# Start of the two-lane (row-tiled) matmul phase: order of the opening slots, their evidence products, and the lead of the lower lane

A Trainium2 kernel in raw Bass, reviewed for correctness before it was run.

## The reference

~~~python
import numpy as np
import jax
import jax.numpy as jnp
def _softmax(x, axis=-1):
    return jax.nn.softmax(x, axis=axis)
def _gelu(x):
    return jax.nn.gelu(x, approximate=True)
def _silu(x):
    return jax.nn.silu(x)
def _sigmoid(x):
    return jax.nn.sigmoid(x)
def _layernorm(x, axis=-1, eps=1e-05):
    m = jnp.mean(x, axis=axis, keepdims=True)
    v = jnp.var(x, axis=axis, keepdims=True)
    return (x - m) / jnp.sqrt(v + eps)
def _scatter_add(tgt, idx, src, axis=0):
    return tgt.at[idx].add(src)
def _segment_sum(src, seg, n):
    return jax.ops.segment_sum(src, seg, n)
kernel_name = 'mk_pixart_seq_d1_seqx_r4_8f379d'
def setup_inputs(seed: int=0):
    np.random.seed(seed)
    _w = jnp.asarray
    def _rec_inputs():
        import jax
        import jax.numpy as jnp
        _rk = jax.random.key(seed)
        x = -0.0003929 + 0.9999 * jax.random.normal(jax.random.fold_in(_rk, 1), (8, 512, 256), jnp.float32)
        _lenS = 512 - jax.random.randint(jax.random.fold_in(_rk, 7), (8,), 0, max(1, 512 // 4) + 1, jnp.int32)
        _lenS2 = 64 - jax.random.randint(jax.random.fold_in(_rk, 8), (8,), 0, max(1, 64 // 4) + 1, jnp.int32)
        cond_1024 = 0.00782532 + 1.00527 * jax.random.normal(jax.random.fold_in(_rk, 11), (8, 256), jnp.float32)
        _ctx_1024P = jax.random.normal(jax.random.fold_in(_rk, 12), (8, 16, 256), jnp.float32)
        _ctx_1024c = jax.random.dirichlet(jax.random.fold_in(_rk, 512), 0.3 * jnp.ones((16,), jnp.float32), (8, 64))
        _ctx_1024t = jnp.einsum('bsk,bkd->bsd', _ctx_1024c, _ctx_1024P)
        _ctx_1024t = _ctx_1024t * jax.lax.rsqrt(jnp.mean(jnp.square(_ctx_1024t)) + 1e-12) * 0.953939
        ctx_1024 = -0.000761806 + 0.999296 * (_ctx_1024t + 0.3 * jax.random.normal(jax.random.fold_in(_rk, 612), (8, 64, 256), jnp.float32))
        return (x, cond_1024, ctx_1024)
    x, cond_1024, ctx_1024 = _rec_inputs()
    def _L0_xcond_setup():
        import jax, jax.numpy as jnp
        import numpy as np
        H = 256
        RH = 2 * H
        E = 3
        B, T, P = (8, 512, 64)
        LN_EPS = 1e-05
        def _layer_norm(x, gamma, beta):
            mu = jnp.mean(x, axis=-1, keepdims=True)
            var = jnp.mean(jnp.square(x - mu), axis=-1, keepdims=True)
            return (x - mu) * jax.lax.rsqrt(var + LN_EPS) * gamma + beta
        key = jax.random.key(seed)
        ks = jax.random.split(key, 24)
        s = lambda fan_in: 1.0 / np.sqrt(fan_in)
        inp = {'mix_hidden_states': jax.random.normal(ks[0], (B, T, H), jnp.float32), 'global_anchor': jax.random.normal(ks[1], (B, H), jnp.float32), 'prototype_bank': jax.random.normal(ks[2], (B, P, H), jnp.float32), 'ln_gamma': jnp.ones((H,), jnp.float32), 'ln_beta': jnp.zeros((H,), jnp.float32), 'Wq': jax.random.normal(ks[3], (H, H), jnp.float32) * s(H), 'Wk': jax.random.normal(ks[4], (H, H), jnp.float32) * s(H), 'Wv': jax.random.normal(ks[5], (H, H), jnp.float32) * s(H), 'router_W': jax.random.normal(ks[6], (3 * H, E), jnp.float32) * s(3 * H), 'router_b': jnp.zeros((E,), jnp.float32), 'e_w1': jax.random.normal(ks[7], (E, 3 * H, RH), jnp.float32) * s(3 * H), 'e_b1': jnp.zeros((E, RH), jnp.float32), 'e_w2': jax.random.normal(ks[8], (E, RH, H), jnp.float32) * s(RH), 'e_b2': jnp.zeros((E, H), jnp.float32), 'gate_w1': jax.random.normal(ks[9], (3 * H, H), jnp.float32) * s(3 * H), 'gate_b1': jnp.zeros((H,), jnp.float32), 'gate_w2': jax.random.normal(ks[10], (H, H), jnp.float32) * s(H), 'gate_b2': jnp.zeros((H,), jnp.float32), 'out_w': jax.random.normal(ks[11], (H, H), jnp.float32) * s(H), 'out_b': jnp.zeros((H,), jnp.float32)}
        return inp
    _L0_xcond_all = _L0_xcond_setup()
    _L0_xcond_in = {k: v for k, v in _L0_xcond_all.items() if k in ('ln_gamma', 'ln_beta', 'Wq', 'Wk', 'Wv', 'router_W', 'router_b', 'e_w1', 'e_b1', 'e_w2', 'e_b2', 'gate_w1', 'gate_b1', 'gate_w2', 'gate_b2', 'out_w', 'out_b')}
    del _L0_xcond_all
    return {'x': x, 'cond_1024': cond_1024, 'ctx_1024': ctx_1024, 'L0_xcond_ln_gamma': _L0_xcond_in['ln_gamma'], 'L0_xcond_ln_beta': _L0_xcond_in['ln_beta'], 'L0_xcond_Wq': _L0_xcond_in['Wq'], 'L0_xcond_Wk': _L0_xcond_in['Wk'], 'L0_xcond_Wv': _L0_xcond_in['Wv'], 'L0_xcond_router_W': _L0_xcond_in['router_W'], 'L0_xcond_router_b': _L0_xcond_in['router_b'], 'L0_xcond_e_w1': _L0_xcond_in['e_w1'], 'L0_xcond_e_b1': _L0_xcond_in['e_b1'], 'L0_xcond_e_w2': _L0_xcond_in['e_w2'], 'L0_xcond_e_b2': _L0_xcond_in['e_b2'], 'L0_xcond_gate_w1': _L0_xcond_in['gate_w1'], 'L0_xcond_gate_b1': _L0_xcond_in['gate_b1'], 'L0_xcond_gate_w2': _L0_xcond_in['gate_w2'], 'L0_xcond_gate_b2': _L0_xcond_in['gate_b2'], 'L0_xcond_out_w': _L0_xcond_in['out_w'], 'L0_xcond_out_b': _L0_xcond_in['out_b']}
def reference(x, cond_1024, ctx_1024, L0_xcond_ln_gamma, L0_xcond_ln_beta, L0_xcond_Wq, L0_xcond_Wk, L0_xcond_Wv, L0_xcond_router_W, L0_xcond_router_b, L0_xcond_e_w1, L0_xcond_e_b1, L0_xcond_e_w2, L0_xcond_e_b2, L0_xcond_gate_w1, L0_xcond_gate_b1, L0_xcond_gate_w2, L0_xcond_gate_b2, L0_xcond_out_w, L0_xcond_out_b):
    import jax
    import jax.numpy as jnp
    def _L0_xcond_ref(mix_hidden_states, global_anchor, prototype_bank, ln_gamma, ln_beta, Wq, Wk, Wv, router_W, router_b, e_w1, e_b1, e_w2, e_b2, gate_w1, gate_b1, gate_w2, gate_b2, out_w, out_b):
        import jax, jax.numpy as jnp
        import numpy as np
        H = 256
        RH = 2 * H
        E = 3
        B, T, P = (8, 512, 64)
        LN_EPS = 1e-05
        def _layer_norm(x, gamma, beta):
            mu = jnp.mean(x, axis=-1, keepdims=True)
            var = jnp.mean(jnp.square(x - mu), axis=-1, keepdims=True)
            return (x - mu) * jax.lax.rsqrt(var + LN_EPS) * gamma + beta
        x = mix_hidden_states
        nx = _layer_norm(x, ln_gamma, ln_beta)
        q = nx @ Wq
        k = prototype_bank @ Wk
        v = prototype_bank @ Wv
        scores = jnp.einsum('bth,bph->btp', q, k) * H ** (-0.5)
        weights = jax.nn.softmax(scores, axis=-1)
        evidence = jnp.einsum('btp,bph->bth', weights, v)
        anchor = jnp.broadcast_to(global_anchor[:, None, :], nx.shape)
        combined = jnp.concatenate([nx, evidence, anchor], axis=-1)
        router_logits = combined @ router_W + router_b
        router_probs = jax.nn.softmax(router_logits, axis=-1)
        h = jax.nn.silu(jnp.einsum('btc,ecr->bter', combined, e_w1) + e_b1)
        expert_out = jnp.einsum('bter,erh->bteh', h, e_w2) + e_b2
        routed = jnp.sum(expert_out * router_probs[..., None], axis=-2)
        g = jax.nn.sigmoid(jax.nn.silu(combined @ gate_w1 + gate_b1) @ gate_w2 + gate_b2)
        refined_delta = g * (routed @ out_w + out_b)
        return x + refined_delta
    x = _L0_xcond_ref(x, cond_1024, ctx_1024, L0_xcond_ln_gamma, L0_xcond_ln_beta, L0_xcond_Wq, L0_xcond_Wk, L0_xcond_Wv, L0_xcond_router_W, L0_xcond_router_b, L0_xcond_e_w1, L0_xcond_e_b1, L0_xcond_e_w2, L0_xcond_e_b2, L0_xcond_gate_w1, L0_xcond_gate_b1, L0_xcond_gate_w2, L0_xcond_gate_b2, L0_xcond_out_w, L0_xcond_out_b)
    return x
_drawn_inputs = setup_inputs
def setup_inputs(seed=0):
    import zlib
    import numpy as np
    out = dict(_drawn_inputs(seed))
    spreads = {'L0_xcond_ln_gamma': (1.0, 0.2),
     'L0_xcond_ln_beta': (0.0, 0.622),
     'L0_xcond_router_b': (0.0, 0.8),
     'L0_xcond_e_b1': (0.0, 0.41),
     'L0_xcond_e_b2': (0.0, 0.1),
     'L0_xcond_gate_b1': (0.0, 0.8),
     'L0_xcond_gate_b2': (0.0, 0.8),
     'L0_xcond_out_b': (0.0, 0.1)}
    factors = {}
    for name, (base, spread) in spreads.items():
        noise = np.random.default_rng([zlib.crc32(name.encode()), seed]).standard_normal(out[name].shape)
        drawn = base * np.exp(spread * noise) if base else spread * noise
        out[name] = jnp.asarray(drawn.astype(out[name].dtype))
    for name, factor in factors.items():
        out[name] = (out[name] * factor).astype(out[name].dtype)
    return out
~~~

## The kernel before

This version passed the check below.

Parts that the change does not touch are left out, as marked.

~~~python
from contextlib import ExitStack
import concourse.bass as bass
from concourse import mybir
F32 = mybir.dt.float32
F32R = mybir.dt.float32r
ALU = mybir.AluOpType
ACT = mybir.ActivationFunctionType
AX_X = mybir.AxisListType.X
PART = 128
LN_EPS = 1e-05
SPLIT_PASSES = ((0, 0), (0, 1), (1, 0))
HI, LO = 0, 1
def build(nc, x, cond, ctx, ln_gamma, ln_beta, Wq, Wk, Wv, router_W, router_b,
          e_w1, e_b1, e_w2, e_b2, gate_w1, gate_b1, gate_w2, gate_b2, out_w, out_b, out):
    B, T, H = x.shape
    NP = ctx.shape[1]
    E, _, R = e_w1.shape
    KC = H // PART
    NT = T // PART
    GB = H // PART
    EB = R // PART
    NB = GB + E * EB
    NCOL = NB * PART
    RP = 4
    TURN0 = 1
    NPAIR = B // 2
    STACK0 = 3
    assert 2 * NP == PART and B * NP == 512 and T == 512 and KC == 2
    FIRST = [0] + [GB + EB * e for e in range(E)]
    COUNT = [GB] + [EB] * E
    COLS = [slice(f * PART, (f + n) * PART) for f, n in zip(FIRST, COUNT)]
    NG = 1 + E
    GROUP_OF = [g for g in range(NG) for _ in range(COUNT[g])]
    FIRST_NORM = (2, 3)
    NORM_SLOTS = ((8, 13), (7, 9)) + (B - 2) * ((4, 8),)
    SUM_SLOTS = ((), (10, 12)) + (B - 2) * ((9, 10),)
    QUADS = 4
    QROWS = PART // QUADS
    assert QUADS * KC * QROWS == H
    LAG = 2
    SLOTS = B * NB
    EARLY = 2
    LANES0 = 2 * NB
    LANE_LAG = LAG + 1
    BEHIND = 11
    HALF = PART // 2
    es = ExitStack()
    with es:
        def sb(name, shape, dt=F32):
            return es.enter_context(nc.sbuf_tensor(name, shape, dt))
        def sem(name):
            return es.enter_context(nc.semaphore(name))
        NJ = T // QROWS
        HRING = 3
        SC = NP + 2 * RP
        VGAP = 16
        VCOL = VGAP + NCOL
        ROUTER = slice(GB * PART, GB * PART + RP)
        VCOLS = [slice(0, ROUTER.stop)] + [slice(VGAP + c.start, VGAP + c.stop) for c in COLS[1:]]
        VDST = [COLS[0]] + VCOLS[1:]
        NROWS = NB + 4 * KC + E * KC + B * KC
        ident = sb("ident", [PART, PART])
        ones8 = sb("ones8", [8, PART])
        zb = sb("zb", [PART, NB, B])
        cols = sb("cols", [PART, NROWS])
        part_red = sb("part_red", [NP, 2, NJ])
        whole_red = sb("whole_red", [NP, 2, NJ])
        w1n = sb("w1n", [PART, 2, KC, NCOL], F32R)
        w2 = sb("w2", [PART, 2, E * EB, H], F32R)
        gw2 = sb("gw2", [PART, 2, GB, H], F32R)
        vw = sb("vw", [PART, 2, NCOL], F32R)
        nx = sb("nx", [PART, 2, 2, KC, T], F32R)
        h = sb("h", [PART, HRING, 2, T], F32R)
        wT = sb("wT", [PART, 2, T], F32R)
        hf = sb("hf", [PART, 2, T])
        nxf = sb("nxf", [PART, KC, T])
# ... lines 77 to 88 left out
        CT = 32
        first_use = ExitStack()
        qkr = first_use.enter_context(nc.sbuf_tensor("qkr", [PART, 2, KC, STACK0, SC], F32R))
        z_rows = first_use.enter_context(nc.sbuf_tensor("z_rows", [PART, PART], F32))
        cond_cols = first_use.enter_context(nc.sbuf_tensor("cond_cols", [PART, KC, CT], F32))
        first_use.close()
        wTx = sb("wTx", [PART, 2, T], F32R)
        fill = sb("fill", [PART, 32])
        ve = sb("ve", [PART, NT])
# ... lines 98 to 100 left out
        xq_blocks = xq[:, :, :].rearrange("p j (k a) -> p k j a", k=KC)
        warm = h[:, HRING - 1, LO, 0:2 * PART]
        nxf_blocks = nxf[:, :, :].rearrange("p k (j b) -> p k j b", b=QROWS)
        soft_blocks = soft[:, :].rearrange("p (j a) -> p j a", a=QROWS)
# ... lines 105 to 109 left out
        RK = 3 * KC
# ... lines 111 to 114 left out
        C_COND = C_B2 + E * KC
        C_GB2 = C_COND + B * KC
        C_OUTB = C_GB2 + KC
# ... lines 118 to 135 left out
        rdiff_dram = nc.dram_tensor("rdiff_dram", [E - 1, H], F32, kind="Internal").ap()
        xhat_dram = nc.dram_tensor("xhat_dram", [T, H], F32, kind="Internal").ap()
        prob_dram = nc.dram_tensor("prob_dram", [RP, T], F32, kind="Internal").ap()
        WORK = 5120 + 8
        gap = sb("gap", [PART, 8])
        raw = ExitStack()
        w1v = raw.enter_context(nc.sbuf_tensor("w1v", [PART, KC, VCOL], F32))
        vT = raw.enter_context(nc.sbuf_tensor("vT", [PART, KC, B * NP], F32))
        STAGES = 3
        stage = raw.enter_context(nc.sbuf_tensor("stage", [PART, STAGES, KC, 512], F32))
        work = raw.enter_context(nc.sbuf_tensor("work", [PART, WORK], F32))
# ... lines 147 to 167 left out
        HI_STAGE = (None, 2, 0, 1)
        stage_hi = sb("stage_hi", [PART, STAGES, KC, 512], F32R)
        kept = sb("kept", [PART, 3584])
        VGATE = VCOLS[0].stop
        HIGHS = KC * VGATE + KC * (B * NP - PART)
# ... lines 173 to 176 left out
        VREST = KC * (B * NP - PART)
# ... lines 178 to 180 left out
        VSPLITS = ("w1v1", "w1v3", "w1v2", "w1v0", "vT")
        VSPLIT = {n: i + 1 for i, n in enumerate(VSPLITS)}
        bank = [es.enter_context(nc.psum_tensor(f"bank{i}", [PART, 512], F32)) for i in range(8)]
        GT_BANK = (4, 6)
        PAIR_BANK = (7, 7, 7, 7)
        LANE_PAIR_BANK = 6
        FIRST_PAIR_BANK = (4, 3, 7, 7)
        B2_BANK = 6
        ZBIAS_BANK = (2, 5, 7, 7)
        def pair_bank(pair, g):
            return FIRST_PAIR_BANK[g] if pair == 0 else PAIR_BANK[g] if pair == 1 else LANE_PAIR_BANK
        ZB, AB, MB = (0, 1, 2), (3, 4, 5), (6, 7)
        SUMS = (AB[1], MB[1], AB[0], AB[2])
        LAST_BANKS = (AB[0], AB[2], AB[1], MB[1])
        def sum_bank(u):
            return SUMS[u % 4] if u >= 2 * NG * (LANES0 // NB) else AB[u % 3]
        assert (2 * (NG * B - 1)) % 4 == 2
        s_x = sem("s_x")
# ... lines 199 to 201 left out
        s_rows, s_eb2, s_wk, s_wq, s_wv = (sem(n) for n in ("s_rows", "s_eb2", "s_wk", "s_wq", "s_wv"))
        s_ctx = [sem(f"s_ctx{n}") for n in range(2)]
        s_wr, s_ow, s_owq, s_gw2 = (sem(n) for n in ("s_wr", "s_ow", "s_owq", "s_gw2"))
        s_w1v = [sem(f"s_w1v{c}") for c in range(NG)]
        s_stage = [sem(f"s_stage{i}") for i in range(STAGES)]
        s_dup = [sem(f"s_dup{c}") for c in range(NG)]
        s_out = sem("s_out")
        s_pool0 = sem("s_pool0")
        s_prep = sem("s_prep")
        s_warm = sem("s_warm")
        s_pv = sem("s_pv")
        s_pa = sem("s_pa")
        s_w1hi, s_w1lo = sem("s_w1hi"), sem("s_w1lo")
        s_gwhi, s_gwlo = sem("s_gwhi"), sem("s_gwlo")
        s_zbc, s_zcp, s_zbt = sem("s_zbc"), sem("s_zcp"), sem("s_zbt")
        s_zb = sem("s_zb")
        s_b2p, s_b2o = sem("s_b2p"), sem("s_b2o")
        s_vwp, s_phi, s_plo = sem("s_vwp"), sem("s_phi"), sem("s_plo")
        s_vhi, s_vlo = sem("s_vhi"), sem("s_vlo")
        s_ewT, s_ehi, s_elo = sem("s_ewT"), sem("s_ehi"), sem("s_elo")
        s_owhi, s_owlo = sem("s_owhi"), sem("s_owlo")
        s_fold, s_fhi, s_flo = sem("s_fold"), sem("s_fhi"), sem("s_flo")
        s_ve, s_rstd, s_xhat = sem("s_ve"), sem("s_rstd"), sem("s_xhat")
        s_xT, s_nf, s_nhi, s_nlo = sem("s_xT"), sem("s_nf"), sem("s_nhi"), sem("s_nlo")
        s_sc, s_d, s_e, s_wc, s_whi, s_wT = (sem(n) for n in ("s_sc", "s_d", "s_e", "s_wc", "s_whi", "s_wT"))
        s_vr, s_lg, s_lgq, s_d3, s_e3, s_ph = (sem(n) for n in ("s_vr", "s_lg", "s_lgq", "s_d3", "s_e3", "s_ph"))
        s_sclow = sem("s_sclow")
        s_wTx = sem("s_wTx")
        s_zlow, s_alow, s_sclo, s_lglo, s_vwlo, s_w2a = (sem(n) for n in (
            "s_zlow", "s_alow", "s_sclo", "s_lglo", "s_vwlo", "s_w2a"))
        s_betas, s_rg, s_rgw, s_rload = (sem(n) for n in ("s_betas", "s_rg", "s_rgw", "s_rload"))
        s_rsum = sem("s_rsum")
        s_z = sem("s_z")
        s_h = sem("s_h")
        s_hlo = sem("s_hlo")
        s_w2f = sem("s_w2f")
        s_w2 = sem("s_w2")
        s_acc = sem("s_acc")
        s_comb = sem("s_comb")
        s_tg = sem("s_tg")
        s_gate, s_tgp, s_pair, s_base, s_tgq = (sem(n) for n in ("s_gate", "s_tgp", "s_pair", "s_base", "s_tgq"))
        s_y, s_yq = sem("s_y"), sem("s_yq")
        s_o = sem("s_o")
        s_vc = sem("s_vc")
        blk = es.enter_context(nc.Block())
        staged = [("n", 0), ("c", 0), ("n", 1), ("c", 1), ("w2", 0), ("n", 2), ("c", 2), ("w2", 1),
                  ("n", 3), ("c", 3), ("w2", 2)]
        assert NG == 4
        def stage_of(kind, g):
            u = staged.index((kind, g))
            transfers = sum(1 if k == "c" else QUADS for k, _ in staged[u % STAGES:u + 1:STAGES])
            return u % STAGES, (s_stage[u % STAGES], 16 * transfers)
        FIRST_PLAN = {0: ["b2o","ewT0"], 1: ["zt1"], 2: ["b2+","rm_+"], 3: ["owhi","fold0","owlo","ewt1","shi2"], 4: ["zb2","zc2","px_","ehi1","slo2+","elo1+","pr_"], 5: ["zt2","za2"], 6: ["rb","ewt2","fold1","split3","ehi2","elo2+"], 7: ["xt","vwp3"], 8: ["fold2","nx","vsplit1"], 9: ["zb3","zc3","sc+","vsplit3"], 10: ["zt3","za3","vsplit2"], 11: ["ex+", "wg"], 12: ["whi+"], 13: ["wlo+"]}
        SECOND_PLAN = {0: ["lg_+"], 1: ["px_+"], 2: ["pr_", "vsplit0"], 3: ["vsplit4"], 4: ["nx"], 6: ["vwp0", "sc+"], 7: ["vwp1+"], 8: ["ex", "wg"], 9: ["vwp2+"], 10: ["wlo"], 11: ["whi", "vwp3"], 12: ["lg+"], 13: ["pr", "wtx"]}
        THIRD_PLAN = {0: ["px_"], 2: ["nx"], 3: ["rs"], 5: ["sc"], 6: ["wg"], 7: ["ex", "wlo"], 8: ["whi"], 9: ["wtx"],
                      11: ["lg"], 12: ["pr", "px+"]}
        EVEN_PLAN = {1: ["vwe3"], 2: ["nx"], 3: ["rs"], 5: ["sc"], 6: ["wg"], 7: ["ex", "wlo"], 8: ["whi"], 9: ["wtx"],
                     11: ["lg"], 12: ["pr", "px+"]}
        ODD_PLAN = {1: ["vwp0"], 2: ["nx"], 3: ["vwp1", "rs"], 5: ["sc"], 6: ["wg"], 7: ["ex", "wlo"], 8: ["whi"],
                    9: ["vwp2", "wtx"], 12: ["lg"], 13: ["pr", "px+"]}
        PLANS = (FIRST_PLAN, SECOND_PLAN, THIRD_PLAN)
        PE_STEPS = ("sc", "lg", "vwp", "vwe", "b2", "fold", "zb", "zt")
        def plan(engine, b, j, when):
            nxt = b + 1
            at = PLANS[b] if b < len(PLANS) else ODD_PLAN if b % 2 == 1 else EVEN_PLAN
            steps = []
            for now in at.get(j, ()) if nxt < B else ():
                inner = now.endswith("+")
                now = now.rstrip("+")
                name = now.rstrip("0123456789")
                n = int(now[len(name):] or 0)
                if now in ("b2", "b2o"):
                    name, n = now, 0
                of = b if name.endswith("_") else nxt
                name = name.rstrip("_")
                args, pre, post = {
                    "nx": ((nxt,), {"act": ["nx_hi"], "dve": ["nx_lo"]}, {}),
                    "sc": ((nxt,), {"act": ["score_low"]} if nxt >= STACK0 else {}, {"dve": ["score_max"]}),
                    "ex": ((nxt,), {"act": ["exp"]}, {}),
# ... lines 281 to 313 left out
                else:
# ... lines 315 to 317 left out
                    steps += [(f, *args) for f in post.get(engine, []) if when == late]
            if when == "post" and engine == "act" and j == GB + LAG - 1:
                steps.append(("gate_tanh", b))
            if when == "post" and engine == "act" and j == GB + LAG + 1:
                steps.append(("gate_factor", b))
            sums = []
# ... lines 324 to 341 left out
        PREP = {n: i + 1 for i, n in enumerate(
            ("wkT", "wqT", "pT0", "gT0", "pT1", "gT1", "qk0", "cols", "qk1", "vT0", "vT1", "lb", "lb_bc"))}
        PV = {n: i + 1 for i, n in enumerate(("wkT", "pT0", "pT1", "cols", "qk0", "qk1", "lb", "lb_bc"))}
        PA = {n: i + 1 for i, n in enumerate(("wqT", "pT0", "gT0", "pT1", "gT1", "qk0", "qk1", "vT0", "vT1"))}
# ... lines 346 to 349 left out
        def quad_rows(v):
            if len(v.shape) == 2:
                return v.rearrange("(q k a) n -> k q a n", k=KC, a=QROWS)
            return v.rearrange("(q k a) -> k q a", k=KC, a=QROWS)
# ... lines 354 to 362 left out
        ROW_LOADS = len(small) + 2
# ... lines 364 to 402 left out
        def _(sp):
# ... lines 404 to 423 left out
            def load_p(b):
# ... lines 425 to 430 left out
                sp.dma_start(p_bc12[:, :, :].rearrange("p e t -> p (e t)"),
                             prob_dram[1:E].rearrange("e t -> (e t)").partition_broadcast(PART)).then_inc(s_pbc, 16)
            def first_layer(g, part):
                w = gate_w1 if g == 0 else e_w1[g - 1]
                return w[part * H:(part + 1) * H, :]
# ... lines 436 to 462 left out
            def load_vw(b, g):
                sp.wait_ge(s_plo, NG * (b // 2) + g + 1)
                sp.wait_ge(s_phi, NG * (b // 2) + g + 1)
                if b >= 1:
                    sp.wait_ge(s_z, NB * (b - 1) + FIRST[g] + COUNT[g])
                r = NP * (b % 2)
                for half in range(2):
                    sp.dma_start(vw[NP * half:NP * (half + 1), :, COLS[g]].bitcast(F32),
                                 vw_pair[r:r + NP, :, VDST[g]].bitcast(F32))\
                      .then_inc(s_dup[g], 16)
                if g == 0:
                    if b >= 1:
# ... lines 475 to 550 left out
        ew = [nx[:, 1, part, :, :] for part in (HI, LO)]
        def summed(s):
            b, j = divmod(s, NB)
            return s + 1 - (NG * b + GROUP_OF[j])
        def h_tile(s, part):
            return h[:, s % HRING, part, :]
        last_w2 = nxf[:, 0, 0:H]
        @blk.tensor
        def _(pe):
            readers = {}
            def take(i, last_reader=None):
# ... lines 562 to 564 left out
                return bank[i]
            def split_product(dst, pairs, first=True, last=True):
                n = len(pairs) * len(SPLIT_PASSES)
                i = 0
# ... lines 569 to 601 left out
            def logits(b):
                pe.wait_ge(s_wT, b + 1)
                pe.wait_ge(s_vr, 32 * (b + 1))
                pe.matmul(bank[MB[0]][0:SC, :], vr[:, :], wT[:, b % 2, :], start=b >= STACK0, stop=True,
                          skip_group_check=True).then_inc(s_lg, 1)
            def pair_product(pair, g):
                pe.wait_ge(s_w1v[g], 16)
# ... lines 609 to 762 left out
            def first_layer_nx(s):
# ... lines 764 to 773 left out
                dst = (bank[ZB[s % 3]] if s >= 3 else take(ZB[s % 3]))[:, :]
                block = slice(j * PART, (j + 1) * PART)
                split_product(dst, [(lambda part, k=k: w1n[:, part, k, block],
                                     lambda part, k=k: nx[:, b % 2, part, k, :]) for k in range(KC)], last=False)
            def first_layer_evidence(s):
                b, j = divmod(s, NB)
                g = GROUP_OF[j]
                if j == 0:
                    pe.wait_ge(s_wT, b + 1)
                if j == FIRST[g]:
                    pe.wait_ge(s_dup[g], 32 * (b + 1))
                for part in (HI, LO):
                    mm = pe.matmul(bank[ZB[s % 3]][:, :], vw[:, part, j * PART:(j + 1) * PART],
                                   wT[:, b % 2, :], start=False, stop=part == LO)
                mm.then_inc(s_z, 1)
            def second_half(s, m):
                b, j = divmod(s, NB)
                g = GROUP_OF[j]
                c = j - FIRST[g]
                place = sum_bank(2 * (NG * b + g) + m)
                if c == 0:
                    take(place, (s_tg, 2 * b + m + 1) if g == 0 else (s_comb, 2 * (E * b + g - 1) + m + 1))
                half = slice(m * PART, (m + 1) * PART)
                for i, (w, a) in enumerate(SPLIT_PASSES):
                    lhs = gw2[:, w, c, half] if g == 0 else w2[:, w, j - GB, half]
                    mm = pe.matmul(bank[place][:, :], lhs, h_tile(s, a), start=c == 0 and i == 0,
                                   stop=c == COUNT[g] - 1 and i == 2, skip_group_check=True)
                return mm
            def second_layer(s):
                b, j = divmod(s, NB)
                g = GROUP_OF[j]
                c = j - FIRST[g]
                pe.wait_ge(s_hlo, s + 1)
                if b == 0 and g == 0 and c == 0:
                    pe.wait_ge(s_gwhi, GB)
# ... lines 809 to 818 left out
                else:
                    mm.then_inc(s_w2, 1)
            def last_group():
                for p, place in enumerate(LAST_BANKS):
                    m, i = divmod(p, 2)
                    half = slice(m * PART, (m + 1) * PART)
                    tokens = slice(i * T // 2, (i + 1) * T // 2)
                    o = take(place)[:, tokens]
                    for s in range(SLOTS - EB, SLOTS - 1):
                        pe.wait_ge(s_h, 2 * (s + 1))
                        for n, (w, a) in enumerate(((HI, HI), (LO, HI), (HI, LO))):
                            if a == LO:
                                pe.wait_ge(s_hlo, s + 1)
                            pe.matmul(o, w2[:, w, s - (B - 1) * NB - GB, half], h_tile(s, a)[:, tokens],
                                      start=s == SLOTS - EB and n == 0, stop=False)
                    pe.wait_ge(s_w2f, 1)
                    pe.wait_ge(s_h, 2 * SLOTS - 1)
                    pe.matmul(o, last_w2[:, half], hf[:, (SLOTS - 1) % 2, tokens], start=False, stop=True)\
                      .then_inc(s_acc, 1)
            below, above = slice(0, HALF), slice(HALF, PART)
            def half_scores(b, rows):
                dst = take(MB[0], (s_d, b + 1)) if rows is below else bank[MB[0]]
                if rows is above:
                    pe.wait_ge(s_sclo, b - STACK0 + 1)
                for part, ready in ((HI, s_nhi), (LO, s_nlo)):
                    for k in range(KC):
                        if rows is below:
                            pe.wait_ge(ready, KC * b + k + 1)
                        done = rows is above and part == LO and k == KC - 1
                        mm = pe.matmul(dst[0:2 * NP, :], qk_pair[rows, k, b - STACK0, :, :].rearrange("p a n -> p (a n)"),
                                       nx[rows, b % 2, part, k, :], start=rows is below and part == HI and k == 0,
                                       stop=done, skip_group_check=True)
                        if rows is below and part == LO and k == KC - 1:
                            mm.then_inc(s_sclo, 1)
                        if done:
                            mm.then_inc(s_sc, 1)
                        yield
            def half_logits(b, rows):
                if rows is below:
                    pe.wait_ge(s_wT, b + 1)
                    pe.wait_ge(s_vr, 32 * (b + 1))
                    take(MB[0], (s_lgq, b + 1))
                else:
                    pe.wait_ge(s_lglo, b - STACK0 + 1)
                mm = pe.matmul(bank[MB[0]][0:SC, :], vr[rows, :], wT[rows, b % 2, :], start=rows is below,
                               stop=rows is above, skip_group_check=True)
                mm.then_inc(s_lglo if rows is below else s_lg, 1)
                yield
            def half_pair(pair, g, rows):
                place = LANE_PAIR_BANK
                if rows is below:
                    take(place, (s_plo, NG * pair + g + 1))
                else:
                    pe.wait_ge(s_vwlo, NG * (pair - 2) + g + 1)
                n = VCOLS[g].stop - VCOLS[g].start
                first = (pair - 1) * PART
                v = (vT_hi[rows, :, first:first + PART], vT_lo[rows, :, PART + first:2 * PART + first])
                w = (w1v_hi[g][rows, :, :], w1v_lo[rows, :, VCOLS[g]])
                for k in range(KC):
                    for i, (a, c) in enumerate(SPLIT_PASSES):
                        done = rows is above and k == KC - 1 and i == 2
                        mm = pe.matmul(bank[place][:, 0:n], v[a][:, k, :], w[c][:, k, :],
                                       start=rows is below and k == 0 and i == 0, stop=done, skip_group_check=True)
                        if rows is below and k == KC - 1 and i == 2:
                            mm.then_inc(s_vwlo, 1)
                        if done:
                            mm.then_inc(s_vwp, 1)
                        yield
            half_steps = {"sc": half_scores, "lg": half_logits, "vwp": half_pair, "vwe": half_pair}
            def half_plan(b, j, rows):
                for name, *args in plan("pe", b, j, "pre"):
                    yield from half_steps[name](*args, rows)
            def half_nx(s, rows, passes):
                b, j = divmod(s, NB)
                if rows is below and j == 0:
                    pe.wait_ge(s_nlo, KC * (b + 1))
                    pe.wait_ge(s_nhi, KC * (b + 1))
                block = slice(j * PART, (j + 1) * PART)
                for i in passes:
                    k, (a, c) = i // 3, SPLIT_PASSES[i % 3]
                    if rows is above and i == 0:
                        pe.wait_ge(s_zlow, s - LANES0 + 1)
                    if rows is below and i == 0:
                        pe.wait_ge(s_h, 2 * (s - 2) - (s - 3 >= LANES0))
                    pe.matmul(bank[ZB[s % 3]][:, :], w1n[rows, a, k, block], nx[rows, b % 2, c, k, :],
                              start=rows is below and i == 0, stop=False, skip_group_check=True)
                    yield
            def half_evidence(s, rows):
                b, j = divmod(s, NB)
                g = GROUP_OF[j]
                if rows is below:
                    if j == 0:
                        pe.wait_ge(s_wT, b + 1)
                    if j == 1:
                        pe.wait_ge(s_wTx, b - 1)
                    if j == FIRST[g]:
                        pe.wait_ge(s_dup[g], 32 * (b + 1))
                moving = (wT, wTx)[j % 2]
                high = rows is (below, above)[j % 2]
                for part in (HI, LO) if high else (HI,):
                    done = part == (LO if high else HI)
                    mm = pe.matmul(bank[ZB[s % 3]][:, :], vw[rows, part, j * PART:(j + 1) * PART], moving[rows, b % 2, :],
                                   start=False, stop=done and rows is above, skip_group_check=True)
                    if done:
                        mm.then_inc(s_zlow if rows is below else s_z, 1)
                    yield
            def half_second(s, m, rows):
                b, j = divmod(s, NB)
                g = GROUP_OF[j]
                c = j - FIRST[g]
                place = sum_bank(2 * (NG * b + g) + m)
                if rows is below:
                    pe.wait_ge(s_hlo, s + 1)
                    if c == 0:
                        take(place, (s_tg, 2 * b + m + 1) if g == 0 else (s_comb, 2 * (E * b + g - 1) + m + 1))
                    elif m == 0 and s - 1 >= LANES0 - LAG:
                        pe.wait_ge(s_w2a, summed(s - 1) - summed(LANES0 - LANE_LAG))
                    else:
                        pe.wait_ge(s_w2, summed(s - 1))
                else:
                    pe.wait_ge(s_alow, KC * (s - LANES0 + LAG) + m + 1)
                half = slice(m * PART, (m + 1) * PART)
                for i, (w, a) in enumerate(SPLIT_PASSES):
                    lhs = gw2[rows, w, c, half] if g == 0 else w2[rows, w, j - GB, half]
                    mm = pe.matmul(bank[place][:, :], lhs, h_tile(s, a)[rows, :], start=rows is below and c == 0 and i == 0,
                                   stop=rows is above and c == COUNT[g] - 1 and i == 2, skip_group_check=True)
                    if rows is below and i == 2:
                        mm.then_inc(s_alow, 1)
                    elif i == 2:
                        mm.then_inc(s_acc if c == COUNT[g] - 1 else s_w2a if m == 0 else s_w2, 1)
                    yield
            def lower():
                for s in range(LANES0, SLOTS):
                    yield from half_plan(*divmod(s, NB), below)
                    yield from half_nx(s, below, range(6))
                    yield from half_evidence(s, below)
                    if LANES0 < s < SLOTS - EB + LANE_LAG:
                        yield from half_second(s - LANE_LAG, 0, below)
                        yield from half_second(s - LANE_LAG, 1, below)
            def upper():
                for s in range(LANES0, SLOTS):
                    again = LANES0 < s < SLOTS - EB + LANE_LAG
                    yield from half_plan(*divmod(s, NB), above)
                    yield from half_nx(s, above, range(3))
                    if again:
                        yield from half_second(s - LANE_LAG, 0, above)
                        yield from half_second(s - LANE_LAG, 1, above)
                    yield from half_nx(s, above, range(3, 6))
                    yield from half_evidence(s, above)
            first_layer_nx(0)
            first_layer_nx(1)
            anchor_product(1)
            pair_product(0, 2)
            for s in range(LANES0):
                b, j = divmod(s, NB)
                if s < SLOTS:
                    if s == 0:
                        first_layer_evidence(s)
                        logits(0)
                    run_plan(steps, "pe", b, j, "pre")
                    if s >= EARLY:
                        first_layer_nx(s)
                    run_plan(steps, "pe", b, j, "mid")
                    if s > 0:
                        first_layer_evidence(s)
                if s >= LAG:
                    second_layer(s - LAG)
            low, high = lower(), upper()
            for _ in range(BEHIND):
                next(low)
            for _ in low:
                next(high)
            for _ in high:
                pass
            last_group()
        def h_free(eng, s):
            b, j = divmod(s, NB)
            g = GROUP_OF[j]
            if j == FIRST[g] + COUNT[g] - 1:
                eng.wait_ge(s_acc, 2 * (NG * b + g + 1))
            else:
                eng.wait_ge(s_w2, summed(s))
        @blk.scalar
        def _(act):
            load_router(act)
            for name in small:
                load_rows(act, name)
            def nx_hi(b):
                if b == 1:
                    act.wait_ge(s_fold, 2 * E)
                for k in range(KC):
                    act.wait_ge(s_nf, KC * b + k + 1)
                    if b >= 2 and k == 0:
                        act.wait_ge(s_z, NB * (b - 1))
                    act.copy(nx[:, b % 2, HI, k, :], nxf[:, k, :]).then_inc(s_nhi, 1)
            def score_low(b):
                act.wait_ge(s_sc, b + 1)
                act.wait_ge(s_wT, b)
                act.copy(wfull[:, :], bank[MB[0]][NP:2 * NP, :]).then_inc(s_sclow, 1)
            def exp(b):
                act.wait_ge(s_d, b + 1)
                act.activation(soft[:, :], soft[:, :], ACT.Exp, scale=H ** -0.5).then_inc(s_e, 1)
            def w_hi(b):
                act.wait_ge(s_wc, b + 1)
                if b >= 2:
                    act.wait_ge(s_z, NB * (b - 1))
                act.copy(wT[0:NP, b % 2, :], wfull[:, :]).then_inc(s_whi, 1)
            def w_swap(b):
                act.wait_ge(s_wT, b + 1)
                if b >= 4:
                    act.wait_ge(s_z, NB * (b - 1))
                act.copy(wTx[HALF:PART, b % 2, :], wT[0:HALF, b % 2, :])
                act.copy(wTx[0:HALF, b % 2, :], wT[HALF:PART, b % 2, :]).then_inc(s_wTx, 1)
            def exp_router(b):
                act.wait_ge(s_d3, b + 1)
                act.activation(lge[:, :, :], lg[:, :, 0:E], ACT.Exp).then_inc(s_e3, 1)
            def pair_hi(pair, g):
                act.wait_ge(s_vwp, NG * pair + g + 1)
                if pair >= 1:
                    act.wait_ge(s_dup[g], 32 * 2 * pair)
                    if g == 0:
                        act.wait_ge(s_vr, 32 * 2 * pair)
# ... lines 1041 to 1048 left out
            def fold_hi(e):
                for i in range(2):
                    act.wait_ge(s_fold, 2 * e + i + 1)
                    act.copy(w2[:, HI, e * EB + 2 * i:e * EB + 2 * i + 2, :].rearrange("p i h -> p (i h)"),
                             bank[MB[i]][:, :]).then_inc(s_fhi, 1)
            def gate_tanh(b):
# ... lines 1055 to 1067 left out
            def w1_hi(g):
                i, arrived = stage_of("n", g)
                act.wait_ge(*arrived)
                act.copy(w1n[:, HI, :, COLS[g]], stage[:, i, :, 0:COUNT[g] * PART]).then_inc(s_w1hi, 1)
            def v_hi(n):
                if n == NG:
# ... lines 1074 to 1087 left out
            def z_add(g):
                act.wait_ge(s_zbt, g + 1)
                z = bank[ZBIAS_BANK[g]][:, PART:PART + COUNT[g] * CT].rearrange("p (j c) -> p j c", c=CT)[:, :, 0:B]
                for c in range(COUNT[g]):
                    block = FIRST[g] + c
                    ins = act.activation(zb[:, block, :], z[:, c, :], ACT.Identity, bias=cols[:, C_B1 + block:C_B1 + block + 1])
                ins.then_inc(s_zb, 1)
            steps = {"z_copy": z_copy, "z_add": z_add, "v_hi": v_hi, "nx_hi": nx_hi, "score_low": score_low, "exp": exp, "w_hi": w_hi, "w_swap": w_swap, "exp_router": exp_router,
# ... lines 1096 to 1140 left out
            for s in range(SLOTS):
                b, j = divmod(s, NB)
                run_plan(steps, "act", b, j, "pre")
                if b == 0 and j == FIRST[GROUP_OF[j]]:
                    act.wait_ge(s_zb, GROUP_OF[j] + 1)
                if s == 1:
                    act.wait_ge(s_gwlo, GB)
                act.wait_ge(s_z, s + 1)
                if s >= 2:
                    act.wait_ge(s_hlo, s - 1)
                z = bank[ZB[s % 3]][:, :]
                act.activation(hf[:, s % 2, :], z, ACT.Silu, bias=zb[:, j, b:b + 1]).then_inc(s_h, 1)
# ... lines 1153 to 1167 left out
        def _(dve):
# ... lines 1169 to 1217 left out
            def nx_lo(b):
                if b >= 2:
                    dve.wait_ge(s_z, NB * (b - 1))
                for k in range(KC):
                    dve.wait_ge(s_nhi, KC * b + k + 1)
                    dve.tensor_tensor(nx[:, b % 2, LO, k, :], nxf[:, k, :],
                                      nx[:, b % 2, HI, k, :].bitcast(F32), ALU.subtract).then_inc(s_nlo, 1)
            def over_last(v, n):
                return v.unsqueeze(2).broadcast_to([v.shape[0], NJ, n])
# ... lines 1227 to 1250 left out
            def w_lo(b):
                if b >= 2:
                    dve.wait_ge(s_z, NB * (b - 1))
                dve.wait_ge(s_whi, b + 1)
                dve.tensor_tensor(wT[NP:PART, b % 2, :], wfull[:, :], wT[0:NP, b % 2, :].bitcast(F32),
                                  ALU.subtract).then_inc(s_wT, 1)
            def logit_turn(b):
                dve.wait_ge(s_lg, b + 1)
# ... lines 1259 to 1316 left out
            def out_lo():
                dve.wait_ge(s_owhi, 1)
                dve.tensor_tensor(ow[LO], ow_raw, ow[HI].bitcast(F32), ALU.subtract).then_inc(s_owlo, 1)
            def ew_lo(e):
                dve.wait_ge(s_ehi, e)
                dve.tensor_tensor(ew[LO], ewT, ew[HI].bitcast(F32), ALU.subtract).then_inc(s_elo, 1)
            def fold_lo(e):
                for i in range(2):
# ... lines 1325 to 1329 left out
            def w1_lo(g):
                i, _ = stage_of("n", g)
                dve.wait_ge(s_w1hi, g + 1)
                dve.tensor_tensor(w1n[:, LO, :, COLS[g]], stage[:, i, :, 0:COUNT[g] * PART],
                                  w1n[:, HI, :, COLS[g]].bitcast(F32), ALU.subtract).then_inc(s_w1lo, 1)
            def z_bias(g):
                blocks = slice(FIRST[g], FIRST[g] + COUNT[g])
# ... lines 1337 to 1485 left out
            for s in range(SLOTS + LAG):
# ... lines 1487 to 1497 left out
                if s < SLOTS - 1:
# ... lines 1499 to 1501 left out
                    dve.tensor_tensor(h_tile(s, LO), hf[:, s % 2, :], h_tile(s, HI).bitcast(F32),
                                      ALU.subtract).then_inc(s_hlo, 1)
                if s >= LAG:
                    if LANES0 <= s < SLOTS:
# ... lines 1506 to 1529 left out
        def _(pool):
# ... lines 1531 to 1567 left out
            def router_out():
                pool.wait_ge(s_rg, 1)
                for e in range(E - 1):
                    rows = rdiff_dram[e].rearrange("(q k a) -> q a k", q=QUADS, a=QROWS)
                    for q in range(QUADS):
                        pool.dma_start(rows[q], rg[q * QROWS:(q + 1) * QROWS, :, e],
                                       allow_slow_non_contiguous=True).then_inc(s_rgw, 16)
            def router_in():
                pool.wait_ge(s_vwp, NG)
# ... lines 1577 to 1630 left out
_INS = ["x", "cond_1024", "ctx_1024", "L0_xcond_ln_gamma", "L0_xcond_ln_beta", "L0_xcond_Wq", "L0_xcond_Wk",
# ... lines 1632 to 1634 left out
def kernel(**inputs):
# ... lines 1636 to 1641 left out
    for name in _INS:
        a = _np.ascontiguousarray(inputs[name])
        arrays[f"in_{name}_dram"] = a
        args.append(nc.dram_tensor(f"in_{name}_dram", a.shape, _mybir.dt.from_np(a.dtype), kind="ExternalInput").ap())
    shape = tuple(inputs["x"].shape)
    args.append(nc.dram_tensor("out_0_dram", shape, _mybir.dt.float32, kind="ExternalOutput").ap())
# ... lines 1648 to 1651 left out
~~~

## The change

The change fills the start of the two-lane phase, where the upper half of the array used to idle while the lower lane ran 11 matmuls ahead. The upper lane now opens with its half of the second layer for slot `LANES0 - LAG`, and the lower lane adds its half afterwards, ordered by a new semaphore `s_aup`. For the first `OPEN` slots the upper lane also takes all three evidence products, reading `vw` and both `wT` and `wTx` on partitions 64–127. The lower lane can then move on straight after its `nx` products, and a lead of `HEAD` matmuls is enough.

~~~diff
--- before.py
+++ after.py
@@ -41,9 +41,10 @@
     SLOTS = B * NB
     EARLY = 2
     LANES0 = 2 * NB
     LANE_LAG = LAG + 1
-    BEHIND = 11
+    OPEN = 3
+    HEAD = 2
     HALF = PART // 2
     es = ExitStack()
     with es:
         def sb(name, shape, dt=F32):
@@ -228,8 +229,9 @@
         s_sclow = sem("s_sclow")
         s_wTx = sem("s_wTx")
         s_zlow, s_alow, s_sclo, s_lglo, s_vwlo, s_w2a = (sem(n) for n in (
             "s_zlow", "s_alow", "s_sclo", "s_lglo", "s_vwlo", "s_w2a"))
+        s_aup = sem("s_aup")
         s_betas, s_rg, s_rgw, s_rload = (sem(n) for n in ("s_betas", "s_rg", "s_rgw", "s_rload"))
         s_rsum = sem("s_rsum")
         s_z = sem("s_z")
         s_h = sem("s_h")
@@ -899,21 +901,35 @@
                     if rows is above and i == 0:
                         pe.wait_ge(s_zlow, s - LANES0 + 1)
                     if rows is below and i == 0:
                         pe.wait_ge(s_h, 2 * (s - 2) - (s - 3 >= LANES0))
-                    pe.matmul(bank[ZB[s % 3]][:, :], w1n[rows, a, k, block], nx[rows, b % 2, c, k, :],
-                              start=rows is below and i == 0, stop=False, skip_group_check=True)
+                    mm = pe.matmul(bank[ZB[s % 3]][:, :], w1n[rows, a, k, block], nx[rows, b % 2, c, k, :],
+                                   start=rows is below and i == 0, stop=False, skip_group_check=True)
+                    if rows is below and i == 5 and s < LANES0 + OPEN:
+                        mm.then_inc(s_zlow, 1)
+                    yield
+            def evidence_ready(s):
+                b, j = divmod(s, NB)
+                g = GROUP_OF[j]
+                if j == 0:
+                    pe.wait_ge(s_wT, b + 1)
+                if j == (0 if s < LANES0 + OPEN else 1):
+                    pe.wait_ge(s_wTx, b - 1)
+                if j == FIRST[g] or s == LANES0 + OPEN:
+                    pe.wait_ge(s_dup[g], 32 * (b + 1))
+            def whole_evidence(s):
+                b, j = divmod(s, NB)
+                evidence_ready(s)
+                for part, moving in ((HI, wTx), (LO, wTx), (HI, wT)):
+                    mm = pe.matmul(bank[ZB[s % 3]][:, :], vw[above, part, j * PART:(j + 1) * PART], moving[above, b % 2, :],
+                                   start=False, stop=moving is wT, skip_group_check=True)
+                    if moving is wT:
+                        mm.then_inc(s_z, 1)
                     yield
             def half_evidence(s, rows):
                 b, j = divmod(s, NB)
-                g = GROUP_OF[j]
                 if rows is below:
-                    if j == 0:
-                        pe.wait_ge(s_wT, b + 1)
-                    if j == 1:
-                        pe.wait_ge(s_wTx, b - 1)
-                    if j == FIRST[g]:
-                        pe.wait_ge(s_dup[g], 32 * (b + 1))
+                    evidence_ready(s)
                 moving = (wT, wTx)[j % 2]
                 high = rows is (below, above)[j % 2]
                 for part in (HI, LO) if high else (HI,):
                     done = part == (LO if high else HI)
@@ -926,46 +942,58 @@
                 b, j = divmod(s, NB)
                 g = GROUP_OF[j]
                 c = j - FIRST[g]
                 place = sum_bank(2 * (NG * b + g) + m)
+                ahead = s == LANES0 - LAG
                 if rows is below:
-                    pe.wait_ge(s_hlo, s + 1)
+                    if ahead:
+                        pe.wait_ge(s_aup, m + 1)
+                    else:
+                        pe.wait_ge(s_hlo, s + 1)
                     if c == 0:
                         take(place, (s_tg, 2 * b + m + 1) if g == 0 else (s_comb, 2 * (E * b + g - 1) + m + 1))
-                    elif m == 0 and s - 1 >= LANES0 - LAG:
+                    elif m == 0 and not ahead:
                         pe.wait_ge(s_w2a, summed(s - 1) - summed(LANES0 - LANE_LAG))
-                    else:
+                    elif not ahead:
                         pe.wait_ge(s_w2, summed(s - 1))
+                elif ahead:
+                    pe.wait_ge(s_hlo, s + 1)
+                    pe.wait_ge(s_w2, summed(s - 1))
                 else:
-                    pe.wait_ge(s_alow, KC * (s - LANES0 + LAG) + m + 1)
+                    pe.wait_ge(s_alow, KC * (s - LANES0 + 1) + m + 1)
                 half = slice(m * PART, (m + 1) * PART)
                 for i, (w, a) in enumerate(SPLIT_PASSES):
                     lhs = gw2[rows, w, c, half] if g == 0 else w2[rows, w, j - GB, half]
                     mm = pe.matmul(bank[place][:, :], lhs, h_tile(s, a)[rows, :], start=rows is below and c == 0 and i == 0,
                                    stop=rows is above and c == COUNT[g] - 1 and i == 2, skip_group_check=True)
-                    if rows is below and i == 2:
-                        mm.then_inc(s_alow, 1)
+                    if i == 2 and rows is (above if ahead else below):
+                        mm.then_inc(s_aup if ahead else s_alow, 1)
                     elif i == 2:
                         mm.then_inc(s_acc if c == COUNT[g] - 1 else s_w2a if m == 0 else s_w2, 1)
                     yield
             def lower():
                 for s in range(LANES0, SLOTS):
                     yield from half_plan(*divmod(s, NB), below)
                     yield from half_nx(s, below, range(6))
-                    yield from half_evidence(s, below)
+                    if s >= LANES0 + OPEN:
+                        yield from half_evidence(s, below)
                     if LANES0 < s < SLOTS - EB + LANE_LAG:
                         yield from half_second(s - LANE_LAG, 0, below)
                         yield from half_second(s - LANE_LAG, 1, below)
             def upper():
+                for m in range(KC):
+                    yield from half_second(LANES0 - LAG, m, above)
                 for s in range(LANES0, SLOTS):
-                    again = LANES0 < s < SLOTS - EB + LANE_LAG
                     yield from half_plan(*divmod(s, NB), above)
                     yield from half_nx(s, above, range(3))
-                    if again:
+                    if LANES0 + 1 < s < SLOTS - EB + LANE_LAG:
                         yield from half_second(s - LANE_LAG, 0, above)
                         yield from half_second(s - LANE_LAG, 1, above)
                     yield from half_nx(s, above, range(3, 6))
-                    yield from half_evidence(s, above)
+                    if s >= LANES0 + OPEN:
+                        yield from half_evidence(s, above)
+                    else:
+                        yield from whole_evidence(s)
             first_layer_nx(0)
             first_layer_nx(1)
             anchor_product(1)
             pair_product(0, 2)
@@ -983,9 +1011,12 @@
                         first_layer_evidence(s)
                 if s >= LAG:
                     second_layer(s - LAG)
             low, high = lower(), upper()
-            for _ in range(BEHIND):
+            for _ in range(2 * len(SPLIT_PASSES)):
+                next(low)
+                next(high)
+            for _ in range(HEAD):
                 next(low)
             for _ in low:
                 next(high)
             for _ in high:
~~~

## The check

The check is the build for the chip, then a run in the instruction-level simulator with its race detector on. The run must end, and the outputs must be finite and agree with the reference within bounds. The ways it can end:

A. it passes
B. a data race: two accesses to the same memory (SBUF, PSUM or DRAM) that nothing orders, a PSUM bank conflict among them
C. a semaphore race: a wait that different increments can meet, or an increment or clear that is not ordered with a wait and can change what the wait sees
D. deadlock or hang: instructions wait on each other for ever, whether the build finds the cycle, the simulator stops, or the run times out
E. NaN or inf turns up in an output or on the way
F. wrong values: finite, but they differ from the reference by more than the check allows
G. a read of memory that was never written or still holds another tile's data, or an access out of bounds
H. the build refuses the kernel: no space, an operand or instruction that the hardware rules do not allow, or a check of the builder such as low-precision accumulation
I. the chip stops the program with an error

## The review, before the run

Constants: NB=14, LANES0=28, SLOTS=112, LAG=2, LANE_LAG=3. Slot 26 is batch 1, j=12, group 3, c=2. Write L1, L2… and H1, H2… for the lane steps. The driver issues six L/H pairs, then L7 and L8, then pairs, so H_k follows L_{k+2}.

**Opening order.**
- Lower: L1-6 nx28, L7-12 nx29, L13-18 second(26), L19-24 nx30, L25-30 second(27), L31-36 nx31, L37 evidence31, L38-43 second(28).
- Upper: H1-6 second(26), H7-15 nx28 and its evidence, H16-24 slot 29, H25-27 nx30, H28-33 second(27), H34-39 the rest of slot 30, H40 nx31.

**z banks.** `if rows is below and i == 5 and s < LANES0 + OPEN` raises `s_zlow` at L6, L12 and L24; `half_evidence` raises it from L37 on. That is one per slot. The upper waits for 1, 2, 3, 4 sit at H7, H16, H25 and H40, each after its increment. Bank reuse by slot s+3 still goes through `s_z`, ScalarE and the `s_h` wait.

**Slot 26, order reversed.** The sums are in banks 5 and 3.
- H1 waits `s_hlo` ≥ 27 and `s_w2` ≥ summed(25)=19, which second_layer(25) reaches before the lanes.
- H3 and H6 raise `s_aup`; L13 and L16 wait for 1 and 2.
- L15 raises `s_w2a` to 1 and L18 raises `s_w2` to 20. These meet slot 27's waits at L25 and L28, and `h_free(26)` before the ring slot is rewritten at slot 29.
- Neither half needs `start`, since c=2.

The two row tiles never write one bank unordered here. Increments of `s_w2` and `s_w2a` from the two tiles are separated by the waits at L25 and L28.

**`s_alow`.** Slot 26 no longer raises it, and the wait is rebased to `KC * (s - LANES0 + 1) + m + 1`. Slot 27 waits for 1 and 2, raised at L27 and L30; H28 and H31 come later. Slot 28 waits for 3 and 4, raised at L40 and L43, before H43 and H46.

**Evidence values.** `load_vw` puts the same rows in both halves of `vw`. `w_swap` puts the high weights in `wTx[HALF:PART]`, and `wT[64:128]` holds the low ones. `whole_evidence` therefore gives HI·hi, LO·hi and HI·lo, the same three products as the split form.

**Evidence readiness.** `s_wT`, `s_wTx` and `s_dup[0]` are waited for at H13. L37 precedes slot 30's evidence at H37, so it needs its own `s_dup[1]` wait; `s == LANES0 + OPEN` supplies it. Moving the `s_wTx` wait from slot 29 to slot 28 makes no cycle: `w_swap(2)` is planned at slot 27 on ScalarE, and the old lower lane also met that wait before z(28) was finished. Reloads of `vw`, `wT`, `wTx` and `nx` wait on `s_z`, which the last evidence matmul raises.

**Generator lengths.** The second-layer work is equal in both lanes (82 slots × 6). Evidence is 121 steps below and 9+122 above, so upper has ten more steps. `next(high)` cannot run out, and the last loop drains it.

**Least trusted: the steady lead.** At slot starts the lower lane now leads by 12 or 13 steps instead of 11 or 12. Upper waits keep their margin, because `s_zlow` arrives within seven or eight steps, plus equal plan steps. The lower `s_w2a` and `s_w2` waits for slot s-4 still follow the upper increments by at least three steps.

What changes is `take` for m=1 at c=0: without plan steps it can now come before z(s-1). The tightest case is group 1 in the last batch, at slot 103. It needs group 3 of batch 6, ended at slot 97, to have been combined. Its second layer is issued in upper slot 100, and z(101) is already out. The combine code is not shown; a combine near slot 100 is safe.

**Build.** `g` is no longer used in `half_evidence`; `above`, `wT` and `wTx` are in scope. One more semaphore is small against the 256 on the core, of which some are reserved. Shapes and partition starts (0 and 64) match operands already used.

Chances: A 86, B 4, C 2, D 4, E 0.5, F 2, G 0.5, H 0.8, I 0.2.

Forecast: A

## The result

The version passed the check. It also gave the right result on a Trainium2 chip.

## An earlier try

An earlier version of this change failed with a data race:

~~~text
RaceCondition: Single-core race (core 0)
READ(vw) without proper synchronization with prior op WRITE(vw) that updates s_dup1 to 80, but this READ only waited on s_dup1 >= 64. The prior op is SDMA packets on HWDGE queue of SP (qSPDynamicHW) engines 0,1,2,3,4,5,6,7,8,9,10,11,12,13,14,15 (#92 on engine 0).
Prior Instruction I-196 :  SP DMACopy wait:S[s_z]>=20 out=[dt.float32@vw_set+256:[[3584, 64], [1792, 2], [1, 512]]] in=[dt.float32@vw_pair_set+272:[[3616, 64], [1808, 2], [1, 512]]] queue=qSPDynamicHW mode=Copy oob_is_err=True cce_op=AluOpType.bypass single_packet=False ant_dge_precooked=False  update:S[s_dup1]+=16
Current Instruction I-1366 :  PE Matmult out=[dt.float32@bank1_set:[[512, 128], [1, 512]]] in=[dt.float32r@wTx_set:[[1024, 64], [1, 512]], dt.float32r@vw_set+384:[[3584, 64], [1, 128]]] start_tensor_calc=False stop_tensor_calc=False tile_size=(64, 128) tile_position=(0, 0)  update:S[s_zlow]++1
~~~

From that version to this one:

~~~diff
--- before.py
+++ after.py
@@ -908,19 +908,19 @@
                         mm.then_inc(s_zlow, 1)
                     yield
             def evidence_ready(s):
                 b, j = divmod(s, NB)
                 g = GROUP_OF[j]
                 if j == 0:
                     pe.wait_ge(s_wT, b + 1)
                 if j == (0 if s < LANES0 + OPEN else 1):
                     pe.wait_ge(s_wTx, b - 1)
-                if j == FIRST[g]:
+                if j == FIRST[g] or s == LANES0 + OPEN:
                     pe.wait_ge(s_dup[g], 32 * (b + 1))
             def whole_evidence(s):
                 b, j = divmod(s, NB)
                 evidence_ready(s)
                 for part, moving in ((HI, wTx), (LO, wTx), (HI, wT)):
                     mm = pe.matmul(bank[ZB[s % 3]][:, :], vw[above, part, j * PART:(j + 1) * PART], moving[above, b % 2, :],
                                    start=False, stop=moving is wT, skip_group_check=True)
                     if moving is wT:
                         mm.then_inc(s_z, 1)
~~~

## Which parts matter

Each of these was run through the same check:

- the change without its part at lines 945 to 946 (from `if rows is below and i == 2:`) of the kernel before: deadlocked ("DeadlockException: Deadlock detected! / simulate(): machine quiescent with 15 timeline(s) still parked — deadlock: /   core 0 I-1304: parked on DeviceAcquire { device: Engine { engine: PE, component: WAIT_STAGE }, role: OTHER, parts: DeviceParts { mask: 65535, mode: 0 } }")

## Why

The opening of the two-lane phase is one PE stream with two interleaved step sequences. The driver issues six pairs, then `HEAD` = 2 lower steps, then pairs. Upper step H_k therefore follows lower step L_{k+2} from H7 on. With LANES0 = 28 and `OPEN` = 3, slots 28 to 30 form the opening and slot 31 is the first with `half_evidence`.

**`vw` at slot 31 (decided by the earlier try).**
- Slot 31 is batch 2, j = 3, group 1, and `FIRST[1]` is 2. The usual wait `j == FIRST[g]` fires at slot 30. That slot's evidence is now `whole_evidence` in the upper lane, at H37.
- The lower lane reads the same group's `vw` at L37, and H37 comes only after L39.
- The earlier try lacked `or s == LANES0 + OPEN`, and its race report matches this count. The read is at `vw_set+384` (3 × 128, so j = 3), with moving operand `wTx`, tile position (0, 0) and an update of `s_zlow`.
- The write waits for `s_z` ≥ 20, which is 14 + 2 + 4, batch 2's load of group 1. The read had waited for 64 where 32 × 3 = 96 was due.
- The added clause makes L37 wait for 96 itself.

**Slot 26 in reversed lane order.**
- H1 to H6 add the upper half into banks 5 and 3. L13 and L16 wait for `s_aup` 1 and 2 before adding the lower half.
- With the changed increment left out, H3 and H6 fall to the `elif` and raise `s_w2a` and `s_w2` instead. The place of the left-out raise, H3, stands before the waiter, L13, in code order.
- L13's `pe.wait_ge(s_aup, m + 1)` then has no raiser anywhere, because the change introduces `s_aup` and raises it only there. PE stops, and the other engines wait on PE.
- That run did deadlock. Its message names a parked PE stage but no semaphore, so L13 as the stopping point is read from the code.
- In the shipped version L15 and L18 raise `s_w2a` and `s_w2`, so slot 27's waits and `h_free(26)` pass only after both halves are done.

**`s_alow`.** Slot 26 no longer raises it. The wait is rebased to `KC * (s - LANES0 + 1) + m + 1`, so slot 27 waits for 1 and 2, raised at L27 and L30 before H28 and H31. With the old offset H28 would wait for 3, which is first raised at L40 behind it, and PE would stop (not run).

**`s_zlow`.** The raise at `i == 5` covers slots 28 to 30 (L6, L12, L24) and `half_evidence` covers slot 31 (L37). The upper waits for 1, 2, 3 and 4 stand at H7, H16, H25 and H40. Without the new raise, H7 would wait for an increment issued only at L37 (not run).

**`wTx`.** `whole_evidence` reads it already at j = 0. The wait moves with `0 if s < LANES0 + OPEN else 1`. Left at j = 1, slot 28 would read `wTx` with no wait on `w_swap(2)` (not run).

**Values.** The upper partitions hold low weights in `wT` and high weights in `wTx`. The three passes give HI·hi, LO·hi and HI·lo, the products of the split form. The order of summation differs.

**Not settled.** No run isolates the `s_alow` offset, the moved `wTx` wait or the value of `HEAD`. The bodies of `take` and of the combine step are left out, so the margin of the longer steady lead rests on the pass alone.

## On a chip

The version also gave the right result on a Trainium2 chip; the number of runs is not shown. The Trainium skill's page "PSUM — Partial Sum Buffer" says that two row tiles writing one bank and quadrant at once can give an error or silently wrong sums. That ordering is therefore one point that a chip run bears on, beside the race detector's own test for PSUM bank conflicts, and the order here rests on the semaphore waits in the code.

## The review in hindsight

The forecast was right. The deciding step was "L37 precedes slot 30's evidence at H37, so it needs its own `s_dup[1]` wait; `s == LANES0 + OPEN` supplies it." The earlier try failed at that read, and the clause named there is the whole difference between the two versions.

Numbering the steps of both lanes made this visible, since the condition `j == FIRST[g]` looks sufficient until one counts which lane issues slot 30's evidence. The same numbering placed `s_aup` (H3 and H6 against L13 and L16); the run with that part left out shows that the changed increment is needed, not where it must stand.

One point stayed open. The review gave least trust to the steady lead, said that the combine code is not shown, and closed with "a combine near slot 100 is safe", which the visible lines cannot confirm. The two failing runs shown concern the hand-over of waits and increments at the opening; neither tests the steady lead. That did not affect the forecast.

## What to carry to other kernels

When work moves from one instruction sequence to another, list every wait that travelled with it and ask whether a reader left behind relied on it. A wait issued once per group covers later readers only if it is issued before them, so number the interleaved steps and compare. When the order of two accumulating halves is reversed, move the waits and increments with the order, and check which half carries `start`: here, the run without the new semaphore's raise deadlocked, and slot 26 could be reversed without moving `start` because c = 2.
